# A change to a kernel

A Trainium2 kernel in raw Bass. Each change is traced through the code before it is run; then its result is given, and at the end why.

## The inputs

From the reference program:

~~~python
kernel_name = 'mk_xattn_ffn_d2_seqx_r4_552c55'
~~~

The reference program's inputs, by name, type and shape:

~~~text
x: float32 [4, 512, 256]
ctx_1024: float32 [4, 1601, 256]
mask_BxSxS2_bk1: bool [4, 512, 1601]
L0_xattn_W_kv: float32 [256, 512]
L0_xattn_b_kv: float32 [512]
L0_xattn_W_q: float32 [256, 256]
L0_xattn_b_q: float32 [256]
L0_xattn_W1: float32 [256, 1024]
L0_xattn_b1: float32 [1024]
L0_xattn_W2: float32 [1024, 256]
L0_xattn_b2: float32 [256]
L0_ffn_norm_w: float32 [256]
L0_ffn_gate_w: float32 [8, 256]
L0_ffn_gate_b: float32 [8]
L0_ffn_mlp1_w: float32 [8, 512, 256]
L0_ffn_mlp1_b: float32 [8, 512]
L0_ffn_mlp2_w: float32 [8, 256, 256]
L0_ffn_mlp2_b: float32 [8, 256]
L1_xattn_Wq: float32 [256, 1024]
L1_xattn_Wk: float32 [256, 1024]
L1_xattn_Wv: float32 [256, 1024]
L1_xattn_Wo: float32 [1024, 256]
L1_xattn_bo: float32 [256]
L1_ffn_router_w: float32 [256, 64]
L1_ffn_router_b: float32 [64]
L1_ffn_w1: float32 [64, 256, 64]
L1_ffn_b1: float32 [64, 64]
L1_ffn_w2: float32 [64, 64, 256]
L1_ffn_b2: float32 [64, 256]
L1_ffn_sw1: float32 [2, 256, 512]
L1_ffn_sb1: float32 [2, 512]
L1_ffn_sw2: float32 [2, 512, 256]
L1_ffn_sb2: float32 [2, 256]
~~~

## The kernel

This version passes the check below. Parts that the changes do not touch are left out, as marked.

~~~python
from contextlib import ExitStack
import concourse.bass as bass
from concourse import mybir
F32 = mybir.dt.float32
BF16 = mybir.dt.bfloat16
F32R = mybir.dt.float32r
U8 = mybir.dt.uint8
I32 = mybir.dt.int32
U32 = mybir.dt.uint32
ACT = mybir.ActivationFunctionType
ALU = mybir.AluOpType
AX = mybir.AxisListType
P = 128
B, S, D = 4, 512, 256
S2 = 1601
KD = D // P
QT = S // P
NT = B * QT
# ... lines 19 to 32 left out
XT_N = NT // 2
NX = (XT_N * P * TOP1 + NP * (P - 1)) // P
# ... lines 35 to 62 left out
def build_program(nc, x, ctxT, ctx, mask, cols, rows, l0_wqT, l0_wkT, l0_wv, l0_w1, l0_w2, gate_wT,
                  mlp1, mlp2, mlp1_bT, mlp2_b, l1_wp, router_w, l1_w1, l1_w2, l1_b2,
                  x1_w1, x1_w2, x1_b1, out):
    with ExitStack() as ctx_all:
# ... lines 67 to 75 left out
        X = keep("X", [P, NT, D])
# ... lines 77 to 93 left out
        x_m = sb("x_m", [P, XT_N, E1], F32R)
        x_rk = sb("x_rk", [P, XT_N, E1])
        stZ.close()
        stZ, sb = arena()
        x_key = sb("x_key", [P, XT_N, E1])
# ... lines 99 to 207 left out
        x_k = [[sb(f"x_k{j}0", [P, XT_N, TOP1])[:, :, :] for j in range(3)]]
# ... lines 209 to 242 left out
        x_w = [sb("x_w0", [P, XT_N, E1])]
# ... lines 244 to 263 left out
        x_k.append([sb(f"x_k{j}1", [P, XT_N, TOP1])[:, :, :] for j in range(3)])
# ... lines 265 to 275 left out
        x_w.append(sb("x_w1", [P, XT_N, E1]))
# ... lines 277 to 284 left out
        memD = dict(w1r=d_w1r, w2r=d_w2r, w1=d_w1, w2=d_w2, hf=d_hf, h=d_h)
# ... lines 286 to 437 left out
        def ln_dve(dve, s, after=None, batches=range(B)):
# ... lines 439 to 445 left out
        def ln_pe(pe, s, after=None, batches=range(B)):
# ... lines 447 to 451 left out
        def ln_act(act, s, after=None, batches=range(B)):
# ... lines 453 to 944 left out
        def high_hidden(eng, F, mem, u, b, m, KTH, ready, source_unit=None):
            eng.wait_ge(ready, (u if source_unit is None else source_unit) * KTH + m + 1)
            wait_past(eng, F["y"], u - 1)
            if eng is nc.scalar:
                i = eng.activation(mem["h"][b % 2][0][:, m, :], mem["hf"][:, m, :], ACT.Copy)
            else:
                i = eng.tensor_copy(mem["h"][b % 2][0][:, m, :], mem["hf"][:, m, :])
            i.then_inc(F["h_hi"], 1)
# ... lines 953 to 1133 left out
        def mb_pe(pe):
# ... lines 1135 to 1246 left out
            def second(q):
                w = e_w2[:, bass.ds(expert[q], 1), :, :]
                pe.wait_ge(SP_["ht_out"], q + 1)
                pe.wait_ge(BR["pre"], q + 1)
                for k in range(KD):
                    last = pe.matmul(PS[:, 4 + q % 2, 0:D], e_ht[q % 2][:, k, :], w[:, 0, k, :], start=False,
                                     stop=k == KD - 1, skip_group_check=True)
                last.then_inc(SP_["y"], 1)
# ... lines 1255 to 1286 left out
            for q in range(GR * NB):
# ... lines 1288 to 1293 left out
                second(q)
                tick(q)
        def mb_act(act):
# ... lines 1297 to 1379 left out
            for m in range(4):
                m_gelu(act, 7, (m,))
                if m:
                    high_hidden(act, M, memM, 7, 7, m - 1, 4, M["act"])
            high_hidden(act, M, memM, 7, 7, 3, 4, M["act"])
# ... lines 1385 to 1430 left out
        def mb_pool(pool):
# ... lines 1432 to 1436 left out
            def high(v, ms=range(4)):
                for m in ms:
                    high_hidden(pool, M, memM, v, v, m, 4, M["act"])
# ... lines 1440 to 1464 left out
        def mb_dve(dve):
# ... lines 1466 to 1473 left out
            def low(v, ms=range(4)):
                for m in ms:
                    low_hidden(dve, M, memM, v, v, m, 4)
# ... lines 1477 to 1616 left out
                    if q == (11, 12, 13, 14)[b]:
                        routed(b)
                for k, part in enumerate([(0, 0, 2), (0, 2, 4), (0, 4, 6), (0, 6, 8)]):
                    if q == 28 + k:
                        combine(dve, 0, range(*part[1:]))
                if q == 32:
                    ln_stats(dve, 2, 0)
                if q == 33:
                    ln_aggregate(dve, 2, 0)
                    ln_variance(dve, 2, 0)
                    combine(dve, 1, range(0, 1))
                if q == 34:
                    combine(dve, 1, range(1, 3))
                if q == 35:
                    ln_scale(dve, 2, 0)
                if q == 36:
                    combine(dve, 1, range(3, 5))
                if q == 37:
                    combine(dve, 1, range(5, 7))
                if q == 38:
                    combine(dve, 1, range(7, 8))
                    ln_low(dve, 2, 0, 0, 6)
                if q == 39:
                    ln_low(dve, 2, 0, 1, 7)
                if q == 40:
                    ln_stats(dve, 2, 1)
                if q == 41:
                    ln_aggregate(dve, 2, 1)
                    ln_variance(dve, 2, 1)
                if q == 45:
                    ln_scale(dve, 2, 1)
            low(1)
            mask_flag_dve(dve)
            dve.wait_ge(BR["w_hi"], 1)
            dve.tensor_tensor(b_gate[1][:, :, :], b_gate_raw[:, :, :], b_gate[0][:, :, :].bitcast(F32),
                              ALU.subtract).then_inc(BR["w_lo"], 1)
            low(2)
            dve.wait_ge(flag_sum, 8)
            dve.tensor_scalar(flag[0:1, :], PS[0:1, 6, 0:1], 1.0, None, ALU.min).then_inc(flag_sum, 1)
            for b in range(2):
                m_add(b)
                moments(b)
                weighted(b)
                normalised_twice(b)
                low(2 * b + 3, (0, 1))
                turned_low(b)
                low(2 * b + 3, (2, 3))
                low(2 * b + 4, (0, 1))
                two_greatest(b)
                their_places(b)
                ownership(b)
                if b == 0:
                    low(4, (2, 3))
            running_counts(0)
            block_counts(0)
            slots(0)
            owners(0)
            low(6, (2, 3))
            m_add(2)
            moments(2)
            table(0)
            weighted(2)
            low(7, (0, 1))
            normalised_twice(2)
            low(7, (2, 3))
            turned_low(2)
            m_add(3)
            moments(3)
            weighted(3)
            two_greatest(2)
            normalised_twice(3)
            swiglu(0)
            swiglu(1)
            back_out(0)
            for q in range(GR * NB):
                if q + 2 < GR * NB:
                    swiglu(q + 2)
                if q + 1 < GR * NB:
                    back_out(q + 1)
                tick(q)
# ... lines 1697 to 1703 stand in the diff
            "piece", "out", "top", "at", "keys", "wk", "staged", "fill0", "fill1", "scat00", "scat01", "scat10", "scat11")}
        XR |= {"const": (A["qp"], 8), "zero": (A["nb"], 16), "rw_in": (M["w_in"], 64), "rw_hi": (M["w1_hi"], 2),
               "rw_lo": (M["w_lo"], 4), "nm": (A["qp_lo"], 8), "exp": (A["u_hi"], 16), "w": (A["u_lo"], 16),
               "m": (A["o_lo"], 8), "own": (A["csum"], 20), "plan": (A["ctx_lo"], 8), "own_of": (A["nat_lo"], 16),
               "rank": (A["w_lo"], 4), "pos": (A["w_hi"], 2)}
        XT = {"tab": (A["w_in"], 32), "zin0": (A["wv_in"], 32), "zin1": (A["ctxT_in"], 64), "zin2": (A["nat_in"], 128),
              "t": (A["s"], 16), "zt": (A["t_out_act"], 64), "w1c": (A["qp_hi"], 8), "z": (A["u"], 16), "silu": (A["exp"], 32),
              "h": (A["t_out_dve"], 64), "y": (A["ut"], 16), "y_out": (A["norm"], 16), "sum": (A["own"], 64),
              "stored0": (SP_["stored0"], 192), "stored1": (SP_["stored1"], 192), "stored2": (SP_["stored2"], 176),
              "stored3": (SP_["stored3"], 176), "rows0": (SP_["moved0"], 768), "rows1": (SP_["moved1"], 256),
              "rows2": (XR["scat00"][0], 4 * TOP1 * 16), "rows3": (XR["scat01"][0], 4 * TOP1 * 16),
              "b2_in": (SP_["b_in"], 48), "b1_in": (SP_["w_in"], 256), "one": (A["pad"], 4), "wt": (A["o"], 8),
              "wt_out": (A["o_hi"], 8)}
        def wait_from(eng, later, value):
            if value > 0:
                eng.wait_ge(later[0], later[1] + value)
        PIECES = 7
        PL_N, OWN_N = 11, 11
        FIELD = (NP - 1).bit_length()
        BIG23 = float(1 << 23)
        def d_first_sync(sp):
            for g in range(2):
                wait_from(sp, XR[f"fill{g}"], FILLS * 16)
            wait_from(sp, XR["wk"], 1)
            sp.dma_start(memD["w1r"][:, :, :], l1_w1[0].rearrange("(k p) n -> p k n", p=P)).then_inc(DM["w_in"], 16)
            sp.dma_start(memD["w2r"][:, :, :], l1_w2[0].rearrange("(k p) n -> p k n", p=P)).then_inc(DM["w_in"], 16)
        def d_first_pool(pool):
            pool.wait_ge(DM["w_in"], 32)
            pool.tensor_copy(memD["w1"][0][0][:, :, :], memD["w1r"][:, :, :]).then_inc(DM["w1_hi"], 1)
            pool.tensor_copy(memD["w2"][0][0][:, :, :], memD["w2r"][:, :, :]).then_inc(DM["w2_hi"], 1)
        def d_first_low(dve, layer):
            dve.wait_ge(DM[f"w{layer}_hi"], 1)
            dve.tensor_tensor(memD[f"w{layer}"][0][1][:, :, :], memD[f"w{layer}r"][:, :, :],
                              memD[f"w{layer}"][0][0][:, :, :].bitcast(F32), ALU.subtract).then_inc(DM["w_lo"], 1)
        def x_fill(sp, g, part):
            if g == 0 and part == 0:
                wait_from(sp, XR["zero"], 1)
            n0, n1 = part * 12, min(part * 12 + 12, NX)
            sp.dma_start(zs2[g][n0 * P:n1 * P].rearrange("(n p) d -> p n d", p=P),
                         x_zero[:, :].unsqueeze(1).to_broadcast([P, n1 - n0, D])).then_inc(XR[f"fill{g}"][0], 16)
        FILLS = -(-NX // 12)
        def x_router_sync(sp):
            sp.dma_start(x_rw_raw[:, :, :], router_w.rearrange("(k p) e -> p k e", p=P)).then_inc(XR["rw_in"][0], 16)
        def x_b1_sync(sp):
            sp.dma_start(x_b1[:, :], x1_b1).then_inc(XT["b1_in"][0], 16)
        def x_zero_pool(pool):
            pool.memset(x_zero[:, :], 0.0).then_inc(XR["zero"][0], 1)
        CONSTS = 16
        def x_constants(pool):
            H = P // 2
            pool.memset(x_one, 1.0).then_inc(XR["const"][0], 1)
            pool.memset(x_sign[:, 0:H], 1.0).then_inc(XR["const"][0], 1)
            pool.memset(x_sign[:, H:P], -1.0).then_inc(XR["const"][0], 1)
            pool.memset(x_c[:, :, :], 0.0).then_inc(XR["const"][0], 1)
            pool.iota(x_iw[:, :], [[1, P]], base=0, channel_multiplier=0).then_inc(XR["const"][0], 1)
            pool.iota(x_ic[:, :], [[0, 1]], base=0, channel_multiplier=1).then_inc(XR["const"][0], 1)
            wait_from(pool, XR["const"], 6)
            pool.affine_select(out=x_upper, in_=x_one, compare_op=ALU.is_gt, fill=0.0,
                               base=0, pattern=[[1, P]], channel_multiplier=-1).then_inc(XR["const"][0], 1)
            pool.tensor_copy(x_ones[:, :], x_one).then_inc(XR["const"][0], 1)
            pool.tensor_copy(x_siota[:, :], x_iw[:, :]).then_inc(XR["const"][0], 1)
            pool.tensor_copy(x_col[:, 0:1], x_ic[:, :]).then_inc(XR["const"][0], 1)
            wait_from(pool, XR["const"], 10)
            pool.tensor_copy(x_n[:, :], x_siota[:, 0:NP]).then_inc(XR["const"][0], 1)
            pool.tensor_scalar(x_ctab[:, :], x_siota[:, 0:E1], 2.0, float(P), ALU.mult, ALU.add).then_inc(XR["const"][0], 1)
            pool.tensor_copy(x_tri[:, :], x_upper).then_inc(XR["const"][0], 1)
            pool.tensor_scalar(x_col[:, 1:2], x_col[:, 0:1], float(H), -1.0, ALU.is_ge, ALU.mult).then_inc(XR["const"][0], 1)
            wait_from(pool, XR["const"], 14)
            pool.tensor_scalar(x_col[:, 2:3], x_col[:, 1:2], 2.0, 1.0, ALU.mult, ALU.add).then_inc(XR["const"][0], 1)
            wait_from(pool, XR["const"], 15)
            pool.tensor_scalar(x_siota[:, :], x_siota[:, :], x_col[:, 2:3], x_col[:, 1:2], ALU.mult, ALU.add
                               ).then_inc(XR["const"][0], 1)
            wait_from(pool, XR["const"], 16)
        def x_router_act(act):
            wait_from(act, XR["rw_in"], 16)
            act.activation(x_rw[0][:, :, :], x_rw_raw[:, :, :], ACT.Copy).then_inc(XR["rw_hi"][0], 1)
        def x_router_dve(dve):
            wait_from(dve, XR["rw_hi"], 1)
            dve.tensor_tensor(x_rw[1][:, :, :], x_rw_raw[:, :, :], x_rw[0][:, :, :].bitcast(F32),
                              ALU.subtract).then_inc(XR["rw_lo"][0], 1)
# ... lines 1784 to 1866 left out
        def x_ranks(pe, g, bank):
            wait_from(pe, XR["out"], g * PIECES + 4)
            wait_from(pe, XR["m"], 2 * g + 2)
            x_ranks_of(pe, range(QT, XT_N), PS[:, bank, 0:QT * E1])
            for j in range(XT_N):
                last = pe.matmul(PS[:, bank, QT * E1:(QT + 1) * E1], x_ones[:, :], x_m[:, j, :], start=j == 0,
                                 stop=j == XT_N - 1)
# ... lines 1874 to 1899 left out
        def x_positions(dve, g):
            wait_from(dve, XR["plan"], g * PL_N + PL_N)
            wait_from(dve, XR["rank"], 2 * g + 2)
            dve.tensor_tensor(x_rk[:, :, :], x_rk[:, :, :],
                              x_st[:, :, :].rearrange("p n s -> p (n s)").unsqueeze(1).to_broadcast([P, XT_N, E1]), ALU.add
# ... lines 1905 to 1907 left out
        def x_places(dve, g):
            wait_from(dve, XR["pos"], 2 * g + 2)
            for i in range(XT_N):
                dve.max(x_top[g][:, i, :], x_rk[:, i, :]).then_inc(XR["top"][0], 1)
            wait_from(dve, XR["top"], (g + 1) * XT_N)
# ... lines 1913 to 1961 left out
        def x_keys(dve, g, part):
            n = g * KEYS_N
            full = [P, XT_N, E1]
# ... lines 1965 to 1969 left out
            if part == 1:
# ... lines 1971 to 1973 left out
                for i in range(XT_N):
# ... lines 1975 to 1977 left out
            if part == 3:
                wait_from(dve, XR["keys"], n + 10)
                for i in range(XT_N):
# ... lines 1981 to 1991 left out
            if part == 7:
                wait_from(dve, XR["keys"], n + 22)
                for i in range(XT_N):
# ... lines 1995 to 2002 left out
        def x_scatter(pool, g, between=None):
            wait_from(pool, XR["at"], g + 1)
            wait_from(pool, XR[f"fill{g}"], FILLS * 16)
            for i in range(XT_N):
                n = g * XT_N + i
# ... lines 2008 to 2017 left out
        def x_all_scattered(eng, g):
            for i in range(2):
                wait_from(eng, XR[f"scat{g}{i}"], XT_N // 2 * TOP1 * 16)
# ... lines 2021 to 2023 left out
        def x_rows(n):
            g, i = n // XT_N, n % XT_N
            return xt_rows[g][i % len(xt_rows[g])]
        def x_rows_in(n):
            g, i = n // XT_N, n % XT_N
            if g == 0:
                return XT[f"rows{i % 2}"], (i // 2 + 1) * TOP1 * 16
            return XT[f"rows{i % 4}"], ((XT_N // 2 if i % 4 < 2 else 0) + i // 4 + 1) * TOP1 * 16
        def x_gather(pool, g):
            x_stored(pool, (g + 1) * NX)
            for i in range(XT_N):
                n = g * XT_N + i
# ... lines 2036 to 2041 left out
        def x_sum(dve, n, k):
            g, i = n // XT_N, n % XT_N
# ... lines 2044 to 2049 left out
        def d_hidden(pe, u, ms=range(4)):
            g, b = u // B, u % B
            if b == 0:
                pe.wait_ge(DM["w_lo"], g * 2 + 1 if u == 0 else g * 2 + 2)
            if g == 0:
                pe.wait_ge(LN["lo"], (3 * B + b) * 2 + 2)
            if u == FIRST:
                wait_from(pe, XT["zt"], GXN)
                wait_from(pe, XT["silu"], GXN)
            for m in ms:
                wait_past(pe, DM["act"], (u - 1) * 4 + m + 1)
                for k in range(KD):
                    last = split_matmul(pe, PS[:, m, :], [w[:, k, m * P:(m + 1) * P] for w in memD["w1"][g % 2]],
                                        [ZT[:, b, h, k, :] for h in range(2)], k == 0, k == KD - 1)
                last.then_inc(DM["h"], 1)
        def d_silu(act, u, ms=range(4)):
            b1 = COLS["l1_b1"][0] + u // B * 4
            if u == FIRST:
                wait_from(act, XT["sum"], XT_N * TOP1)
            for m in ms:
                act.wait_ge(DM["h"], u * 4 + m + 1)
                wait_past(act, DM["h_lo"], (u - 1) * 4 + m + 1)
                act.activation(memD["hf"][:, m, :], PS[:, m, :], ACT.Silu,
                               bias=C[:, b1 + m:b1 + m + 1]).then_inc(DM["act"], 1)
# ... lines 2074 to 2082 left out
        def d_sync(sp):
# ... lines 2084 to 2090 left out
            def load_chunk(c):
# ... lines 2092 to 2094 left out
                if c < 3:
                    sp.wait_ge(DM["y"], 1)
# ... lines 2097 to 2103 left out
            sp.wait_ge(DM["w_lo"], 2)
            sp.dma_start(memD["w1r"][:, :, :], l1_w1[1].rearrange("(k p) n -> p k n", p=P)).then_inc(DM["w_in"], 16)
            sp.dma_start(memD["w2r"][:, :, :], l1_w2[1].rearrange("(k p) n -> p k n", p=P)).then_inc(DM["w_in"], 16)
            for q in range(GXN):
                c, n = chunk_at(q)
                if n == 0 and c >= 1 and c + 2 < 2 * NXC:
                    load_chunk(c + 2)
                wait_from(sp, XT["y_out"], q + 1)
                sp.dma_start(ys2[q // NX][q % NX * P:(q % NX + 1) * P], xt_y[q % NYX][:, :]).then_inc(XT[f"stored{q % NYX}"][0], 16)
            wait_from(sp, XT["y"], GXN)
            sp.dma_start(d_b2[:, :], l1_b2).then_inc(XT["b2_in"][0], 16)
        def d_pe(pe):
            def second(u, tiles=range(QT)):
                g, b = u // B, u % B
                if tiles[0] == 0:
                    pe.wait_ge(DM["h_lo"], u * 4 + 4)
                    if u == 0:
                        pe.wait_ge(DM["w_lo"], 2)
                    if u == FIRST:
                        wait_from(pe, XT["y_out"], GXN)
                    wait_past(pe, x_done[3], u * 2)
                    if g == ES - 1:
                        wait_from(pe, XT["one"], B)
                        wait_from(pe, XT["wt_out"], b + 1)
                        wait_from(pe, XT["b2_in"], 16)
                for i in tiles:
                    o = PS[:, 4 + i // 2, (i % 2) * D:(i % 2 + 1) * D]
                    for k in range(4):
                        last = split_matmul(pe, o, [h[:, k, i * P:(i + 1) * P] for h in memD["h"][b % 2]],
                                            [w[:, k, :] for w in memD["w2"][g % 2]], k == 0, k == 3 and g < ES - 1)
                    if g == ES - 1:
                        last = pe.matmul(o, d_wT[b][:, i * P:(i + 1) * P], d_b2[:, :], start=False, stop=True)
                if tiles[-1] == QT - 1:
                    last.then_inc(DM["y"], 1)
            def turn_weights(b):
                wait_from(pe, XR["w"], b + 1)
                wait_from(pe, XT["wt_out"], b)
                wait_from(pe, XR["out"], 2 * PIECES)
                for i in range(QT):
                    last = pe.transpose(PS[0:E1, 6, i * P:(i + 1) * P], x_w[b // 2][:, b % 2 * QT + i, :], ident[:, :])
                last.then_inc(XT["wt"][0], 1)
            def turned(q):
                c, n = chunk_at(q)
                if q == 0:
                    pe.wait_ge(DM["act"], FIRST * 4)
                if n == 0:
                    wait_from(pe, XT[f"zin{c % 3}"], (c // 3 + 1) * 16)
                if q < 3:
                    wait_from(pe, XT["zt"], q - 1)
                for k in range(KD):
                    last = pe.transpose(PS[:, q % 2, k * P:(k + 1) * P], xt_z[c % 3][:, n, k * P:(k + 1) * P], ident[:, :])
                last.then_inc(XT["t"][0], 1)
            def first(q):
                wait_from(pe, XT["w1c"], q + 1)
                if q < 3:
                    wait_from(pe, XT["zt"], q + 1)
                if q == 2:
                    wait_from(pe, XT["silu"], 1)
                for k in range(KD):
                    last = pe.matmul(PS[:, 2 + q % 2, 0:P], xt_w1c[q % 3][:, k, :], xt_zt[q % 4][:, k, :], start=k == 0,
                                     stop=k == KD - 1)
                last.then_inc(XT["z"][0], 1)
            pair = {}
            def owner(q):
                g, n = q // NX, q % NX
                if n == 0:
                    wait_from(pe, XR["out"], g * PIECES + 6)
                if n % 4 == 0:
                    four = four_pairs(pe, x_of[g][0:1, n // 4:n // 4 + 1])
                    for j in range(4):
                        pair[q + j] = four[j]
            def second_of(q):
                if q < 2:
                    wait_from(pe, XT["h"], q + 1)
                    pe.wait_ge(x_done[3], FIRST * 2)
                else:
                    wait_from(pe, XT["y_out"], q - 1)
                pe.matmul(PS[:, 4 + q % 2, 0:D], xt_h[q % 3][:, :], xt_w2[:, bass.ds(pair[q], 1), :].squeeze(1), start=True,
                          stop=True).then_inc(XT["y"][0], 1)
            def tick(q):
                if q == 2:
                    x_ranks(pe, 1, 6)
                if q == 14:
# ... lines 2187 to 2193 stand in the diff
            for j in range(2):
                ln_turn(pe, 3, B - 1, j, 7, freed=1)
# ... lines 2196 to 2204 stand in the diff
                turned(q)
            for q in range(2):
                owner(q)
                first(q)
            for q in range(GXN):
                if q + 3 < GXN:
                    turned(q + 3)
                if q + 2 < GXN:
                    owner(q + 2)
                    first(q + 2)
                second_of(q)
                tick(q)
            d_hidden(pe, FIRST)
            for u in range(FIRST, DU):
                if u + 1 < DU:
                    d_hidden(pe, u + 1)
                if u < FIRST + B:
                    turn_weights(u - FIRST)
                second(u)
        def d_act(act):
            def split(g):
                act.wait_ge(DM["w_in"], g * 32 + 32)
                wait_from(act, XT["y"], GXN)
                act.activation(memD["w1"][g][0][:, :, :], memD["w1r"][:, :, :], ACT.Copy).then_inc(DM["w1_hi"], 1)
                act.activation(memD["w2"][g][0][:, :, :], memD["w2r"][:, :, :], ACT.Copy).then_inc(DM["w2_hi"], 1)
            def weights_out(b):
                wait_from(act, XT["wt"], b + 1)
                act.activation(d_wT[b][0:E1, :], PS[0:E1, 6, :], ACT.Copy).then_inc(XT["wt_out"][0], 1)
            def turned(q):
                wait_from(act, XT["t"], q + 1)
                if q == 0:
                    act.wait_ge(DM["y"], 1)
                act.activation(xt_zt[q % 4][:, :, :], PS[:, q % 2, 0:D].rearrange("p (k t) -> p k t", k=KD), ACT.Copy
                               ).then_inc(XT["zt"][0], 1)
            pair = {}
            def weights_of(q):
                g, n = q // NX, q % NX
                if n == 0:
                    wait_from(act, XR["out"], g * PIECES + 6)
                if q == 0:
                    wait_from(act, XT["tab"], 64)
                    act.wait_ge(DM["h_lo"], FIRST * 4)
                if n % 4 == 0:
                    four = four_pairs(act, x_of[g][0:1, n // 4:n // 4 + 1])
                    for j in range(4):
                        pair[q + j] = four[j]
                act.activation(xt_w1c[q % 3][:, :, :], xt_w1[:, bass.ds(pair[q], 1), :, :].squeeze(1), ACT.Copy
                               ).then_inc(XT["w1c"][0], 1)
            def silu(q):
                g, n = q // NX, q % NX
                if n == 0:
                    wait_from(act, XR["out"], g * PIECES + 7)
                if q == 0:
                    act.wait_ge(DM["y"], FIRST)
                wait_from(act, XT["z"], q + 1)
# ... lines 2260 to 2266 stand in the diff
            x_exponentials(act, 2)
            x_logits_out(act, 3, 6)
            x_exponentials(act, 3)
            for q in range(3):
                weights_of(q)
            for q in range(3):
                turned(q)
            for q in range(2):
                silu(q)
            for q in range(GXN):
                if q + 3 < GXN:
                    turned(q + 3)
                    weights_of(q + 3)
                if q + 2 < GXN:
                    silu(q + 2)
            split(1)
            for u in range(FIRST, DU):
                for m in range(4):
                    d_silu(act, u, (m,))
                    high_hidden(act, DM, memD, u, u, m, 4, DM["act"])
                if u < FIRST + B:
                    weights_out(u - FIRST)
        def d_pool(pool):
# ... lines 2290 to 2297 stand in the diff
        def d_dve(dve):
            def add_second(u):
                b = u % B
                dve.wait_ge(DM["y"], u + 1)
                if u >= FIRST:
                    wait_from(dve, XR["staged"], 2 * XT_N)
                if u >= B:
                    dve.wait_ge(x_done[3], (u - B) * 2 + 2)
                if u == DU - 2:
                    wait_from(dve, XT["sum"], (XT_N + 4) * TOP1)
                for h in range(2):
                    xs = X[:, b * QT + 2 * h:b * QT + 2 * h + 2, :]
                    dve.tensor_tensor(xs, PS[:, 4 + h, :].rearrange("p (t d) -> p t d", t=2), xs,
                                      ALU.add).then_inc(x_done[3], 1)
            def low(u):
                for m in range(4):
                    low_hidden(dve, DM, memD, u, u, m, 4)
            def split(g):
                for layer in (1, 2):
                    dve.wait_ge(DM[f"w{layer}_hi"], g + 1)
                    dve.tensor_tensor(memD[f"w{layer}"][g][1][:, :, :], memD[f"w{layer}r"][:, :, :],
                                      memD[f"w{layer}"][g][0][:, :, :].bitcast(F32), ALU.subtract).then_inc(DM["w_lo"], 1)
            def mask(q):
                g, n = q // NX, q % NX
                wait_from(dve, XT["silu"], q + 1)
                if n == 0:
                    wait_from(dve, XR["out"], g * PIECES + 7)
                dve.scalar_tensor_tensor(xt_h[q % 3][:, :], x_siota[:, :], x_thr[g][:, n:n + 1], xt_s[q % 3][:, :],
                                         ALU.is_lt, ALU.mult).then_inc(XT["h"][0], 1)
            def out_of(q):
                wait_from(dve, XT["y"], q + 1)
                if q == 0:
                    dve.wait_ge(DM["y"], FIRST)
                wait_from(dve, XT[f"stored{q % NYX}"], 16 * (q // NYX))
                dve.tensor_copy(xt_y[q % NYX][:, :], PS[:, 4 + q % 2, 0:D]).then_inc(XT["y_out"][0], 1)
            def tick(q):
                if q == 0:
                    x_marked(dve, 3)
                    x_members(dve, 3, B - 1)
                if q == 2:
                    x_ranks_in(dve, 1, 6)
                    x_starts(dve, 1)
                if q == 3:
                    x_positions(dve, 1)
                    x_places(dve, 1)
                if q == 8:
                    x_weights(dve, 3)
                if q == 10:
                    x_owners(dve, 1)
                if q == 14:
                    x_tables_in(dve, 1, 6)
                if q == 18:
                    x_biases_in(dve, 1, 6)
                if 20 <= q < 20 + 2 * KEY_PARTS and q % 2 == 0:
                    x_keys(dve, 1, (q - 20) // 2)
                at = q - NX - 15
                if 0 <= at < 10 * XT_N and at % 10 < TOP1:
                    x_sum(dve, at // 10, at % 10)
# ... lines 2356 to 2362 stand in the diff
            x_greatest(dve, 2)
            add_second(0)
            x_probabilities(dve, 2)
            x_greatest_eight(dve, 2)
# ... lines 2367 to 2373 stand in the diff
            x_greatest_eight(dve, 3)
            for q in range(2):
                mask(q)
            for q in range(GXN):
                if q + 2 < GXN:
                    mask(q + 2)
                out_of(q)
                tick(q)
            for b in range(B):
                wait_from(dve, XT["y"], GXN)
                dve.memset(d_wT[b][E1:E1 + ES, :], 1.0).then_inc(XT["one"][0], 1)
            split(1)
            for u in range(FIRST, DU):
# ... lines 2387 to 2393 stand in the diff
                        x_sum(dve, n, k)
            add_second(DU - 1)
            dve.wait_ge(x_done[3], 2 * DU)
            for n in range(XT_N + 4, 2 * XT_N):
                for k in range(TOP1):
                    x_sum(dve, n, k)
        bo_added = sem("c_bo_added")
        def add_bo(pool, b):
            pool.wait_ge(LN["z"], (2 * B + b + 1) * QT)
            pool.tensor_tensor(X[:, b * QT:(b + 1) * QT, :], X[:, b * QT:(b + 1) * QT, :],
                               row("bo").unsqueeze(1).to_broadcast([P, QT, D]), ALU.add).then_inc(bo_added, 1)
        WQ, WK, WV, WO = 0, KD, 2 * KD, 3 * KD
        def chunks(m):
            return [(c, min(512, m["nkp"] - c)) for c in range(0, m["nkp"], 512)]
        def tile_groups(m):
            n = len(m["kt"])
            return [(t, min(4, n - t)) for t in range(0, n, 4)]
        def v_groups(m):
            return tile_groups(m)
        def c_sync(sp, m, F, fast=False):
            if fast:
                for b in range(B):
                    sp.dma_start(c_mu[:, b * QT:(b + 1) * QT, :],
                                 mask[b, :, W0:S2].rearrange("(i p) s -> p i s", p=P)).then_inc(F["mask_in"], 16)
                for b in range(B):
                    wait_past(sp, F["ctx_lo"], b)
                    sp.dma_start(c_cr[:, :, :], ctxT[b, :, W0:S2].rearrange("(k p) s -> p k s", p=P)
                                 ).then_inc(F["ctx_in"], 16)
            def head_pair(pair):
                wait_past(sp, F["w_lo"], pair)
                sp.dma_start(m["wr"][:, :, :], l1_wp[pair]).then_inc(F["w_in"], 16)
                if not fast:
                    def batch(b):
                        it = pair * B + b
                        wait_past(sp, F["ctx_lo"], it)
                        settle(sp)
                        wait_past(sp, F["min"], it * 8)
                        sp.dma_start(g_cr[:, :, :], ctxT[b].rearrange("(k p) s -> p k s", p=P)).then_inc(F["ctx_in"], 16)
                        sp.dma_start(g_mu[:, :, :], mask[b].rearrange("(i p) s -> p i s", p=P)).then_inc(F["mask_in"], 16)
                    each(sp, B, batch, isinstance(pair, int))
            each(sp, PAIRS, head_pair)
        def over_units(eng, fast, start, unit):
            def head_pair(pair):
                start(pair)
                if fast:
                    for b in range(B):
                        unit(pair * B + b, b)
                else:
                    def batch(b):
                        unit(pair * B + b, b)
                    each(eng, B, batch, isinstance(pair, int))
            each(eng, PAIRS, head_pair)
        def c_pe(pe, m, F, fast=False):
            nb = m["sbufs"]
            TB = 2 if fast else 6
            tg, ngr = tile_groups(m), len(tile_groups(m))
            sall = PS[:, 0:4, :].rearrange("p a c -> p (a c)")
            wait_blocks(pe, 2)
            def start(pair):
                pe.wait_ge(F["w_lo"], pair + 1)
                settle(pe)
                if fast:
                    pe.wait_ge(F["ctx_lo"], B)
            def unit(it, b):
                zb = [ZT[:, bass.ds(b, 1), h, :, :] for h in range(2)]
                cc = [c[:, b, :, :] for c in c_c] if fast else g_c
                if not fast:
                    pe.wait_ge(F["ctx_lo"], it + 1)
                wait_past(pe, F["x"], it * 2)
                for k in range(KD):
                    last = split_matmul(pe, PS[:, 4, :], [w[:, WQ + k, :] for w in m["w"]], [z[:, 0, k, :] for z in zb],
                                        k == 0, k == KD - 1)
                last.then_inc(F["q"], 1)
                nch = len(chunks(m))
                for n, (c0, cw) in enumerate(chunks(m)):
                    if n:
                        pe.wait_ge(F["k_lo"], it * nch + n)
                    for k in range(KD):
                        last = split_matmul(pe, PS[:, 5, 0:cw], [w[:, WK + k, :] for w in m["w"]],
                                            [c[:, k, c0:c0 + cw] for c in cc], k == 0, k == KD - 1)
# ... lines 2474 to 2812 left out
        def w_pe(pe, F):
# ... lines 2814 to 2927 left out
            for u in range(UNITS + 2):
                for i in range(QT):
# ... lines 2930 to 2954 left out
                    elif u >= UNITS - 1 and u <= UNITS:
# ... lines 2956 to 2958 left out
                        d_hidden(pe, 0, range(2) if u == UNITS - 1 else range(2, 4))
        def w_act(act, F):
# ... lines 2961 to 3016 left out
            for u in range(UNITS + 1):
                for i in range(QT):
# ... lines 3019 to 3022 left out
                    if i == 0 and u == UNITS:
                        d_silu(act, 0, range(2))
# ... lines 3025 to 3091 left out
        def w_dve(dve, F):
            def low(which, i):
                raw, into = staged(which, i)
                dve.wait_ge(F["w_hi"], SPLITS[which, i])
                dve.tensor_tensor(into[1], raw, into[0].bitcast(F32), ALU.subtract).then_inc(F["w_lo"], 1)
# ... lines 3097 to 3203 left out
            for u in range(UNITS + 2):
                for i in range(QT):
# ... lines 3206 to 3244 left out
                    if i == 0 and u < UNITS:
                        for which, j in splits_in(u - 1):
                            low(which, j)
# ... lines 3248 to 3265 left out
        def g_pe(pe, m, F):
# ... lines 3267 to 3280 left out
            d_hidden(pe, 0)
        def g_act(act, m, F):
# ... lines 3283 to 3294 left out
            d_silu(act, 0, range(2))
# ... lines 3296 to 3438 left out
~~~

## The check

Each version is built for the chip and then run in the instruction-level simulator with its race detector on. The run must end, and the outputs must be finite and agree with the reference within bounds. A version can fail by a data race, a semaphore race, a deadlock, NaN or inf, wrong values, a read of memory that it has not written, or a refusal by the build. The simulator fills memory that was never written with NaN and refuses most reads of bytes that still belong to an earlier tile.

## Change 1, to the kernel above

~~~diff
--- before.py
+++ after.py
@@ -1697,7 +1697,7 @@
         DM = ffn_sems("d", "act")
         attn_done = sem("attn_done")
         DU = ES * B
-        FIRST = 2
+        FIRST = 1
         def from_zero(name):
             return sem(name), 0
         XR = {k: from_zero("x_" + k) for k in (
@@ -2187,7 +2187,6 @@
                     x_tables(pe, 1, 6)
                 if q == 18:
                     x_biases(pe, 1, 6)
-            d_hidden(pe, 1)
             pe.wait_ge(attn_done, 1)
             x_logits(pe, 2, 6)
             second(0, range(2))
@@ -2196,9 +2195,7 @@
                 if j == 0:
                     second(0, range(2, QT))
             x_turn(pe, 2, 6)
-            second(1, range(2))
             x_logits(pe, 3, 6)
-            second(1, range(2, QT))
             x_turn(pe, 3, 6)
             wait_from(pe, XT["tab"], 64)
             for q in range(3):
@@ -2260,7 +2257,6 @@
                 act.activation(xt_s[q % 3][:, :], PS[:, 2 + q % 2, 0:P], ACT.Silu, bias=x_xb[g][:, n:n + 1]
                                ).then_inc(XT["silu"][0], 1)
             d_silu(act, 0, range(2, 4))
-            d_silu(act, 1)
             x_logits_out(act, 2, 6)
             for j in range(2):
                 ln_high(act, 3, B - 1, j, 7)
@@ -2290,8 +2286,6 @@
             for m in range(4):
                 high_hidden(pool, DM, memD, 0, 0, m, 4, DM["act"])
             ln_rstd(pool, 3, [B - 1])
-            for m in range(4):
-                high_hidden(pool, DM, memD, 1, 1, m, 4, DM["act"])
             x_scatter(pool, 1)
             for g in range(2):
                 x_gather(pool, g)
@@ -2356,7 +2350,6 @@
             ln_moments(dve, 3, [B - 1])
             low(0)
             ln_scale(dve, 3, B - 1)
-            low(1)
             for j in range(2):
                 ln_low(dve, 3, B - 1, j, 7)
             x_logits_in(dve, 2, 6)
@@ -2367,7 +2360,6 @@
             x_marked(dve, 2)
             x_members(dve, 2, B - 1)
             x_weights(dve, 2)
-            add_second(1)
             x_logits_in(dve, 3, 6)
             x_greatest(dve, 3)
             x_probabilities(dve, 3)
@@ -2387,7 +2379,7 @@
                 low(u)
                 if u > FIRST:
                     add_second(u - 1)
-                n = XT_N + u - FIRST - 1
+                n = XT_N + u - 3
                 if n >= XT_N and n < XT_N + 4:
                     dve.wait_ge(x_done[3], 2 * u)
                     for k in range(TOP1):
~~~

### Trace

1. Hunks in order.
 - `FIRST = 1`: every wait and loop bound naming `FIRST`.
 - `d_pe`: drops early `d_hidden(pe, 1)` (banks 0-3, `DM["h"]`) and both halves of `second(1, ...)` (banks 4-5, `DM["y"]`).
 - `d_act`: drops `d_silu(act, 1)` (`hf`, `DM["act"]`).
 - `d_pool`: drops unit 1's `high_hidden` (`h[1][0]`, `h_hi`).
 - `d_dve`: drops `low(1)` (`h[1][1]`, `h_lo`) and `add_second(1)` (X[4:8], `x_done[3]`).
 - Tail: `n = XT_N + u - 3`.

2. Does unit 1 still run on every engine? PE: `d_hidden(pe, FIRST)` is unit 1, then the loop from 1 runs `second(1)`. ACT: `range(FIRST, DU)` runs `d_silu` and `high_hidden` for 1. DVE: `low(1)` at u=1, `add_second(1)` at u=2. Each runs once, so the totals of `h`, `act`, `h_hi`, `h_lo`, `y` and `x_done` are unchanged.

3. Can an early wait ask for more than unit 0 gives? `turned(0)` on PE asks `act` 4; `weights_of(0)` asks `h_lo` 4; `silu(0)` and `out_of(0)` ask `y` 1; `second_of(0)` asks `x_done[3]` 2. Unit 0 gives 4, 4, 1 and 2 (two halves of `add_second(0)`). `load_chunk` and ACT's `turned` ask `y` 1. No printed wait needs a second unit. The left-out lines of `d_sync` and `x_gather` cannot be judged.

4. PSUM at the start of the routed loop. Transposes take banks 0-1 after `act` 4, so all four SiLU reads of unit 0 are finished. `first` uses banks 2-3 behind the same PE wait. `second_of(0)` and `(1)` use banks 4 and 5 after `x_done[3]` 2, when both reads of `add_second(0)` are done. No bank is reused early.

5. PSUM at the tail's start. `d_hidden(1)` overwrites banks 0-3 after `XT["zt"]` GXN and `XT["silu"]` GXN. `second(1)` overwrites banks 4-5 after `XT["y_out"]` GXN and `wait_past(pe, x_done[3], 2)`. These close it.

6. Tail handshakes by hand, B = 4, with DU = 8 if ES = 2 (the loads of `l1_w1[0]` and `[1]` and `w[g % 2]` suit this; ES's line is not printed). u=1: PE runs `d_hidden(2)`, which needs `act` 5..8 from unit 1; ACT needs `h` 5..8, already issued, and `h_lo` 1..4 from unit 0. Then `turn_weights(0)`, and `second(1)` needs `h_lo` 8 from `low(1)`. u=2: DVE does `low(2)`, then `add_second(1)` on `y` 2; `second(2)` needs `x_done` 4. u=4: `turn_weights(3)` asks `wt_out` 3, given at ACT's u=1..3; `second(4)` asks `wt_out` 1. u=7: `wt_out` 4, from ACT's u=4. No cycle.

7. Weights. Units 1-3 read set 0; `split(1)` writes set 1, and `d_hidden(4)` asks `w_lo` 4. Set 0 already had to outlive the routed loop for units 2 and 3, so unit 1 finds it.

8. Is X[4:8] raced, now that `add_second(1)` follows the group-0 sums? It names no wait on `XT["sum"]`, and the Trainium skill says queue order on VectorE does not make a same-engine read-after-write safe. But it waits `y` 2; `second(1)` waits `h_lo` 8, whose values descend from `act` of unit 1, and `d_silu` at `u == FIRST` waits `XT["sum"]` at `XT_N * TOP1`. All group-0 sums are therefore complete. The opposite order for X[0:4] closes through `second_of` waiting `x_done` 2 before any routed result exists.

9. Group-1 sums. u=3 gives n=8, u=6 gives n=11. At u=3 `add_second(2)` has run and `dve.wait_ge(x_done[3], 6)` is met by it; X[8] follows. At u=7 `add_second(6)` is `DU - 2` and asks `(XT_N + 4) * TOP1`, given at u=3..6. The old formula would give n=8 at u=2, ahead of `add_second(2)`; the edit keeps the former schedule. `add_second(1)` also waits `staged` 2 * XT_N, produced by pool work outside the tail.

10. Does writing `h[1]` first in the tail overrun routed buffers? Placement is left out. ACT's `split(1)` waits `XT["y"]` GXN, so `xt_h` and `xt_s` have been read; `zt` and `w1c` close through `silu`. The final reads of `xt_y` by store DMAs are covered by no printed wait, but units 2 and 3 wrote `h[0]` and `h[1]` without one either on the printed lines; an overlay there cannot be confirmed.

11. Weighing. No printed line fails. The riskiest access is `add_second(1)` on X[4:8] after the sums, closed by `wait_from(act, XT["sum"], XT_N * TOP1)`. The remaining risk is a fixed count or overlay in left-out lines. The forecast is a pass.

Verdict before the run: it passes the check (chance of passing: 77 in 100).

### Result

The version passed the check. It also gave the right result on a Trainium2 chip.

## Why change 1 passed

A near version failed with a data race:

~~~text
RaceCondition: Single-core race (core 0)
READ(X) without proper synchronization with prior op WRITE(X) which is DVE instruction #2655, but this READ is only synchronized with DVE instructions through #2654.
[cut]
~~~

From that version to this one:

~~~diff
--- before.py
+++ after.py
@@ -2380,5 +2380,5 @@
                 if u > FIRST:
                     add_second(u - 1)
-                n = XT_N + u - FIRST - 1
+                n = XT_N + u - 3
                 if n >= XT_N and n < XT_N + 4:
                     dve.wait_ge(x_done[3], 2 * u)
~~~

The riskiest place is the order of the dense add and the routed sums on X[8:12]. `add_second(2)` reads and writes X[8:12], and its printed waits name no group-1 sum: `XT["sum"]` is asked only at `u == DU - 2`.

With `n = XT_N + u - 3` and XT_N = 8, u=3 gives n=8. By then `add_second(2)` has been issued, and `dve.wait_ge(x_done[3], 2 * u)` asks for 6, reached only when that add is complete. n=9 to 11 follow at u=4 to 6.

The near version kept `n = XT_N + u - FIRST - 1`, which under `FIRST = 1` gives n=8 at u=2. There the wait asks for 4, so the sums into X[8] go before `add_second(2)`, whose printed waits name none of them. The message reports such a read: X was written by DVE #2655, and the READ is synchronized only through #2654. The pair is not named; likely it is the last sum of n=8 against the first half of `add_second(2)`.

The deciding rule is from the VectorE skill page: queue order does not make a same-engine read-after-write safe. The message applies it. The passing run on the chip does not test it, and the near version on a chip is not run.

The trace in hindsight. Step 9 decided it: it computed that the old formula gives n=8 at u=2, ahead of `add_second(2)`, and that the edit restores u=3 with `x_done[3]` at 6; the near version's race bears this out. Step 8 closed the mirror case on X[4:8] through `d_silu`'s wait on `XT["sum"]`.

Step 6 assumed ES = 2, whose line is not printed. Step 9's source for `staged` and step 10's overlay of `h` rested on left-out lines, as did the waits in `d_sync` and `x_gather` in step 3. The pass settles these for this build, including on the chip run; it does not show which left-out line protects them.

To carry over. When a loop's start constant changes, recompute every index derived from it and check that each accumulation into a shared buffer still follows, by a completion wait, the other add to the same rows; VectorE queue order alone does not order the read after the write.
